# Transformer decoder layer: rotary differential self-attention, cross-attention and gated feed-forward

A Trainium2 kernel in raw Bass, and a series of changes to it. Each change is traced through the code, then its result is given.

Each stage runs a hardware loop over the batch in which every engine executes its own instruction stream, ordered by semaphores that a barrier clears at the end of each trip. In `attention`, two batch entries per trip give `NH` head groups of `TT = 4` steps each. The tensor engine computes early scores into two alternating `ps_s` banks, shifted scores into `ps_t`, and sums and outputs into `ps_l` and `ps_o`. The vector engine reads maxima and normalises, Activation takes exponentials and logarithms, gpsimd adds probability tiles, and SP gathers, feeds the maxima back and stores. The tables `uses` and `products` fix the order of the work on `ps_s` and on `ps_l` and `ps_o`, and their positions `use_at` and `product_at` give the counts that the waits on `scores_read` and `products_done` ask for.

## The inputs

The reference program's inputs, by name, type and shape:

~~~text
x: float32 [4, 512, 512]
ctx_1024: float32 [4, 512, 256]
L0_attn_Wq: float32 [512, 512]
L0_attn_Wk: float32 [512, 512]
L0_attn_Wv: float32 [512, 512]
L0_attn_Wo: float32 [512, 512]
L0_attn_lambda_q1: float32 [16]
L0_attn_lambda_k1: float32 [16]
L0_attn_lambda_q2: float32 [16]
L0_attn_lambda_k2: float32 [16]
L0_attn_gamma: float32 [32]
L0_xattn_Wq: float32 [512, 512]
L0_xattn_bq: float32 [512]
L0_xattn_Wk: float32 [256, 512]
L0_xattn_bk: float32 [512]
L0_xattn_Wv: float32 [256, 512]
L0_xattn_bv: float32 [512]
L0_xattn_Wkv_dca: float32 [256, 1024]
L0_xattn_bkv_dca: float32 [1024]
L0_xattn_qn_w: float32 [32]
L0_xattn_qn_b: float32 [32]
L0_xattn_kn_w: float32 [32]
L0_xattn_kn_b: float32 [32]
L0_xattn_kn_dca_w: float32 [32]
L0_xattn_kn_dca_b: float32 [32]
L0_xattn_Wo: float32 [512, 512]
L0_xattn_bo: float32 [512]
L0_ffn_wq_gate: int32 [1408, 512]
L0_ffn_s_gate: float32 [1408]
L0_ffn_wq_up: int32 [1408, 512]
L0_ffn_s_up: float32 [1408]
L0_ffn_wq_down: int32 [512, 1408]
L0_ffn_s_down: float32 [512]
~~~

## The kernel

This version passes the check below. Parts that the changes do not touch are left out, as marked.

~~~python
from contextlib import ExitStack
import concourse.bass as bass
from concourse import mybir
F32 = mybir.dt.float32
F32R = mybir.dt.float32r
I32 = mybir.dt.int32
ALU = mybir.AluOpType
ACT = mybir.ActivationFunctionType
AX_X = mybir.AxisListType.X
ENGINES = [mybir.EngineType.SP, mybir.EngineType.DVE, mybir.EngineType.Activation,
           mybir.EngineType.Pool, mybir.EngineType.PE]
P = 128
B, S, E = 4, 512, 512
H, HW = 16, 32
HD = HW // 2
PAIRS = HD // 2
CD, DCA = 256, 16
MAIN = S - DCA
HID = 1408
TT = S // P
EC = E // P
CC = CD // P
FC = HID // P
G = P // HW
ZERO_POINT = 128.0
LAMBDA_INIT = 0.8 - 0.6 * 2.718281828459045 ** (-0.3 * 12)
RMS_EPS, LN_EPS, HEAD_EPS = 1e-05, 1e-05, 1e-06
BATCHES = 2
LOOP_SEMS = 180
DMA = 16
LN_AND_EXP = "natural_log_exp_and_others"
def loop_over_batch(nc, ctx, names, build, batches=1):
    sems = {n: ctx.enter_context(nc.semaphore(n, num=LOOP_SEMS + i)) for i, n in enumerate(names)}
    with nc.Fori(0, B // batches) as b:
        with nc.Block() as block:
            build(block, b, sems)
        nc.multi_engine_barrier(ENGINES, sems_to_clear=range(LOOP_SEMS, LOOP_SEMS + len(names)))
class Banks:
    def __init__(self, order, tiles, sems):
        self.at = {key: i for i, key in enumerate(order)}
        self.tiles, self.sems = tiles, sems
    @staticmethod
    def names(count):
        return [f"bank_full{n}" for n in range(count)]
    def tile(self, key):
        return self.tiles[self.at[key] % len(self.tiles)]
    def full(self, key):
        return self.sems[f"bank_full{self.at[key] % len(self.tiles)}"]
    def round(self, key):
        return self.at[key] // len(self.tiles)
def three_products(pe, out, weights, moving, first, last):
    (w_hi, w_lo), (m_hi, m_lo) = weights, moving
    pe.matmul(out, w_hi, m_hi, start=first, stop=False)
    pe.matmul(out, w_hi, m_lo, start=False, stop=False)
    return pe.matmul(out, w_lo, m_hi, start=False, stop=last)
def split_weights(nc, ctx, name, sources, width, integers=False, centre=()):
    hi = ctx.enter_context(nc.sbuf_tensor(f"{name}_hi", [P, width * len(sources)], F32R))
    lo = ctx.enter_context(nc.sbuf_tensor(f"{name}_lo", [P, width * len(sources)], F32R))
    where = {}
    slots = 4
    with ExitStack() as inner:
        raw = inner.enter_context(nc.sbuf_tensor(f"{name}_raw", [P, slots, width], I32 if integers else F32))
        mean = inner.enter_context(nc.sbuf_tensor(f"{name}_mean", [P, slots, width // HW], F32))
        raw_in = [inner.enter_context(nc.semaphore(f"{name}_raw_in{n}")) for n in range(slots)]
        hi_done = inner.enter_context(nc.semaphore(f"{name}_hi_done"))
        lo_done = inner.enter_context(nc.semaphore(f"{name}_lo_done"))
        centred = inner.enter_context(nc.semaphore(f"{name}_centred"))
# ... lines 68 to 71 left out
            def _(sp):
                for n, (piece, src) in enumerate(sources):
                    if n >= slots:
                        sp.wait_ge(lo_done, n - slots + 1)
                    sp.dma_start(raw[:, n % slots, :], src).then_inc(raw_in[n % slots], DMA)
# ... lines 77 to 111 left out
def self_projections(nc, t, scratch):
    with ExitStack() as ctx:
        sources = [((m, k), t[m][k * P:(k + 1) * P, :]) for m in ("wq", "wk", "wv") for k in range(EC)]
        w = split_weights(nc, ctx, "w1", sources, E)
        sb = lambda n, shape, dt=F32: ctx.enter_context(nc.sbuf_tensor(n, shape, dt))
        trig = sb("trig", [P, 2, S])
        x_raw = sb("x_raw", [P, EC, S])
        x_hi, x_lo = sb("x_hi", [P, EC, S], F32R), sb("x_lo", [P, EC, S], F32R)
        products = sb("rope_products", [P, 2, 4, S])
        rotated = sb("rotated", [P, 2, 2 * S])
        parts = sb("parts", [P, 2, 2, 2 * S])
        v = sb("v_out", [P, TT, E])
        psum = [ctx.enter_context(nc.psum_tensor(f"ps1_{n}", [P, S], F32)) for n in range(8)]
        trig_in = ctx.enter_context(nc.semaphore("trig_in"))
        with nc.Block() as block:
            @block.sync
            def _(sp):
                sp.dma_start(trig[:, :, :], t["trig"]).then_inc(trig_in, DMA)
                sp.wait_ge(trig_in, DMA)
# ... lines 131 to 137 left out
        def build(block, b, sems):
# ... lines 139 to 157 left out
            def _(act):
# ... lines 159 to 161 left out
                def hi_part(n):
                    act.wait_ge(sems["rotated_ready"], n + 1)
                    if n >= 2:
                        act.wait_ge(sems[f"parts_out{n % 2}"], DMA * (n // 2))
                    act.activation(parts[:, n % 2, 0, :].bitcast(F32R), rotated[:, n % 2, :],
                                   ACT.Copy).then_inc(sems["hi_done"], 1)
                hi_part(0)
                hi_part(1)
                for n in range(TT):
                    act.wait_ge(bank.full(("v", n, 0)), bank.round(("v", n, 0)) + 1)
                    act.activation(v[:, n, :], bank.tile(("v", n, 0))[:, :], ACT.Copy).then_inc(sems["v_done"], 1)
# ... lines 173 to 175 left out
            def _(pool):
                for n in range(len(turns)):
                    pool.wait_ge(sems["products_ready"], n + 1)
                    if n >= 2:
                        pool.wait_ge(sems["hi_done"], n - 1)
                    pool.tensor_tensor(rotated[:, n % 2, 0:S], products[:, n % 2, 0, :], products[:, n % 2, 1, :],
                                       ALU.subtract)
                    pool.tensor_tensor(rotated[:, n % 2, S:2 * S], products[:, n % 2, 2, :],
                                       products[:, n % 2, 3, :], ALU.add).then_inc(sems["rotated_ready"], 1)
                    pool.wait_ge(sems["hi_done"], n + 1)
                    pool.wait_ge(sems["rotated_ready"], n + 1)
# ... lines 187 to 189 left out
            def _(dve):
# ... lines 191 to 195 left out
                for n, (m, j) in enumerate(turns):
# ... lines 197 to 200 left out
                    dve.tensor_tensor(products[:, n % 2, 0, :], bank.tile(even)[:, :], trig[:, 0, :], ALU.mult)
                    dve.tensor_tensor(products[:, n % 2, 2, :], bank.tile(even)[:, :], trig[:, 1, :],
                                      ALU.mult)
                    dve.wait_ge(bank.full(odd), bank.round(odd) + 1)
                    dve.tensor_tensor(products[:, n % 2, 1, :], bank.tile(odd)[:, :], trig[:, 1, :],
                                      ALU.mult)
                    dve.tensor_tensor(products[:, n % 2, 3, :], bank.tile(odd)[:, :], trig[:, 0, :],
                                      ALU.mult).then_inc(sems["products_ready"], 1)
            @block.tensor
            def _(pe):
                for i, key in enumerate(order):
# ... lines 212 to 214 left out
                    for k in range(EC):
# ... lines 216 to 219 left out
                        if m == "v":
                            xk = tuple(a[:, j * P:(j + 1) * P] for a in xk)
                            mm = three_products(pe, bank.tile(key)[:, :], xk, w["wv", k], k == 0, k == EC - 1)
                        else:
                            c = (2 * j + e) * P
                            wk = tuple(a[:, c:c + P] for a in w["w" + m, k])
                            mm = three_products(pe, bank.tile(key)[:, :], wk, xk, k == 0, k == EC - 1)
                    mm.then_inc(bank.full(key), 1)
        loop_over_batch(nc, ctx, names, build)
def attention(nc, t, scratch, kind):
    cross = kind == "cross"
    NHB = H // G if cross else 2 * H // G
    NH = BATCHES * NHB
    RW = HW if cross else HD
    SCALE = float(RW) ** -0.5
    BIAS = 96
    ROWS = BIAS + (4 if cross else 2)
    NK = MAIN if cross else S
    NM = 2 * 16 if cross else 16
    STEPS = NH * TT
    SLOTS, PB = 4, 4
    with ExitStack() as ctx:
        sb = lambda n, shape, dt=F32: ctx.enter_context(nc.sbuf_tensor(f"{kind}_{n}", shape, dt))
# ... lines 243 to 246 left out
        NV = TT + cross
# ... lines 248 to 265 left out
        ps_s = [ctx.enter_context(nc.psum_tensor(f"{kind}_ps_s{n}", [P, S], F32)) for n in range(2)]
        ps_t = [ctx.enter_context(nc.psum_tensor(f"{kind}_ps_t{n}", [P, 2 * S], F32)) for n in range(2)]
        ps_o = ctx.enter_context(nc.psum_tensor(f"{kind}_ps_o", [P, S], F32))
        ps_l = ctx.enter_context(nc.psum_tensor(f"{kind}_ps_l", [P, S], F32))
        sem = lambda n: ctx.enter_context(nc.semaphore(f"{kind}_{n}"))
        const_in, const_set, lam_in, lam_done = sem("const_in"), sem("const_set"), sem("lam_in"), sem("lam_done")
        with nc.Block() as block:
            @block.sync
            def _(sp):
                sp.dma_start(ident[:, :], t["ident"]).then_inc(const_in, DMA)
                sp.dma_start(head_mean[:, :], t["head_mean"]).then_inc(const_in, DMA)
                sp.dma_start(key_rows[BIAS:BIAS + 4, :], t["key_rows"]).then_inc(const_in, DMA)
                if not cross:
                    for n, name in enumerate(("lambda_q1", "lambda_k1", "lambda_q2", "lambda_k2")):
                        sp.dma_start(lam[:, n, :], t[name].partition_broadcast(P)).then_inc(lam_in, DMA)
# ... lines 281 to 289 left out
                    dve.wait_ge(const_in, 3 * DMA)
                    for n in range(SLOTS):
                        for u in range(4):
                            dve.tensor_copy(k_stack[BIAS:ROWS, n, u, :], key_rows[BIAS:ROWS, :])
                else:
                    dve.memset(k_stack[BIAS:ROWS, :, :, :].bitcast(F32), 1.0)
                    dve.wait_ge(lam_in, 5 * DMA)
                    for n in range(2):
                        dve.tensor_tensor(lam_work[:, n, :], lam[:, 2 * n, :], lam[:, 2 * n + 1, :],
                                          ALU.mult).then_inc(lam_done, 1)
                    dve.wait_ge(lam_done, 2)
                    dve.tensor_reduce(lam_sums[:, :], lam_work[:, 0:2, :], AX_X, ALU.add).then_inc(lam_done, 1)
                    dve.tensor_scalar(gamma[:, 1:2], gamma[:, 0:1], 1.0 - LAMBDA_INIT, None, ALU.mult)
                    dve.wait_ge(lam_done, 4)
                    dve.scalar_tensor_tensor(neg_lam[:, :], lam_work[:, 2, 1:2], -LAMBDA_INIT, lam_work[:, 2, 0:1],
                                             ALU.add, ALU.subtract)
            @block.scalar
            def _(act):
                if not cross:
                    act.wait_ge(lam_done, 3)
                    act.activation(lam_work[:, 2, 0:2], lam_sums[:, :], ACT.Exp).then_inc(lam_done, 1)
        def early(h):
            return [("scores", h, u, n) for u in range(4) for n in range(TT)]
        SHARE = (0, 6, 9, 12, 16)
        uses = {-1: early(0) + [("maxima", 0)] + early(1) + [("maxima", 1)]}
        for h in range(NH):
            for c in range(TT):
                u = []
                if c == 0 and 2 <= h + 1 < NH:
                    u.append(("maxima", h + 1))
                if h + 2 < NH:
                    u += early(h + 2)[SHARE[c]:SHARE[c + 1]]
                if not cross and c == 3 and h % 2 == 0 and h:
                    u.append(("rms", h // 2 - 1))
                uses[TT * h + c] = u
        uses[STEPS] = [] if cross else [("rms", NH // 2 - 1)]
        use_at = {key: i for i, key in enumerate(k for st in range(-1, STEPS + 1) for k in uses[st])}
        products = {st: [] for st in range(STEPS + 3)}
        for h in range(NH):
            for c, st in enumerate((2, 2, 3) if cross else (1, 2, 3)):
                products[TT * h + st].append(("pv", h, c))
            products[TT * h + TT] += [("sum_last", h), ("sum_first", h), ("pv", h, TT - 1)]
            if cross:
                products[TT * h + TT + 1] += [("dca_sum", h), ("dca", h)]
        product_at = {key: i for i, key in enumerate(k for st in range(STEPS + 3) for k in products[st])}
        results = [k for k in product_at if k[0] == "dca" or k[0] == "pv" and k[2] == TT - 1]
        result_at = {key: i for i, key in enumerate(results)}
        sum_of = {key: ("dca_sum" if key[0] == "dca" else "sum_first", key[1]) for key in results}
        names = ["v_in0", "v_in1", *(f"{n}{i}" for n in ("stack_in", "bias_in") for i in range(SLOTS)),
                 "scores_ready", "scores_read", "turned_hi", "shifted_ready",
                 "exp_done", "added", "products_done", "log_done", "inverse_done", "output_read",
                 "diff_done", "squares_done", "rms_log", "rms_done", "out_done",
                 "out_stored0", "out_stored1"]
        NOUTB = NHB if cross else NHB // 2
        NOUT = BATCHES * NOUTB
        assert BATCHES == 2
        NB = 4 if cross else 2
        def build(block, b, sems):
            stack_in = [sems[f"stack_in{n}"] for n in range(SLOTS)]
            bias_in = [sems[f"bias_in{n}"] for n in range(SLOTS)]
            out_stored = [sems[f"out_stored{n}"] for n in range(2)]
            def scratch_of(name, batch):
                rest = " ".join("defg"[:len(scratch[name].shape) - 1])
                return scratch[name].rearrange(f"(i j) {rest} -> i j {rest}", j=BATCHES)[bass.ds(b, 1), batch]
            @block.sync
            def _(sp):
                def gather(h):
                    if h >= SLOTS:
                        sp.wait_ge(sems["shifted_ready"], 2 * TT * (h - SLOTS + 1))
                    batch, hb = divmod(h, NHB)
                    for m, stack, kinds in (("q", q_stack, (0, 0, 1)), ("k", k_stack, (0, 1, 0))):
                        for term, part in enumerate(kinds):
                            if cross:
                                src = scratch_of("c" + m, batch)[:, part, hb]
                            else:
                                r0 = (hb % 4) * 4 * HD
                                src = scratch_of(m, batch)[:, part, hb // 4, r0:r0 + 4 * HD]
                            sp.dma_start(stack[term * RW:(term + 1) * RW, h % SLOTS, :, :].bitcast(F32),
                                         src.rearrange("a (c r) n -> r (a c) n", c=4)
                                         ).then_inc(stack_in[h % SLOTS], DMA)
                def bias(h):
                    sp.wait_ge(sems["scores_read"], use_at["maxima", h] + 1)
                    for n in range(NB):
                        part = (m_hi, m_lo)[n % 2]
                        sp.dma_start(
                            q_stack[BIAS + n:BIAS + n + 1, h % SLOTS, :, :].bitcast(F32)
                            .rearrange("a u (t n) -> a (u t) n", t=TT),
                            part[16 * (n // 2):16 * (n // 2) + 16, h % 2, :]).then_inc(bias_in[h % SLOTS], DMA)
                def store(g):
                    sp.wait_ge(sems["out_done"], g + 1)
                    batch, gb = divmod(g, NOUTB)
                    sp.dma_start(scratch_of("ctx" if cross else "attn", batch)[:, gb]
                                 .rearrange("a p n -> p (a n)"), out[:, g % 2, :]).then_inc(out_stored[g % 2], DMA)
                gather(0)
                gather(1)
                for batch in range(BATCHES):
                    sp.dma_start(v[:, batch, :, :].rearrange("p t n -> p (t n)"),
                                 scratch_of("cv" if cross else "v", batch).rearrange("a p n -> p (a n)")
                                 ).then_inc(sems[f"v_in{batch}"], DMA)
                gather(2)
                bias(0)
                gather(3)
                bias(1)
                for h in range(NH):
                    if h + SLOTS < NH:
                        gather(h + SLOTS)
                    if h + 2 < NH:
                        bias(h + 2)
                    if not cross and h % 2 and h > 1:
                        store(h // 2 - 1)
                    if cross and h:
                        store(h - 1)
                store(NOUT - 1)
                for n in range(2):
                    sp.wait_ge(out_stored[n], DMA * ((NOUT + 1 - n) // 2))
            @block.tensor
            def _(pe):
                def run(key):
                    i = use_at[key]
                    if i >= 2:
                        pe.wait_ge(sems["scores_read"], i - 1)
                    bank = ps_s[i % 2]
                    if key[0] == "scores":
                        _, h, u, n = key
                        if u == 0 and n == 0:
                            pe.wait_ge(stack_in[h % SLOTS], 6 * DMA * (h // SLOTS + 1))
                        pe.matmul(bank[:, :], q_stack[0:BIAS, h % SLOTS, u, n * P:(n + 1) * P],
                                  k_stack[0:BIAS, h % SLOTS, u, :], start=True, stop=True
                                  ).then_inc(sems["scores_ready"], 1)
                    elif key[0] == "maxima":
                        pe.wait_ge(sems["scores_read"], use_at["scores", key[1], 3, TT - 1] + 1)
                        pe.transpose(bank[0:NM, 0:P], neg_max[:, key[1] % 2, :], ident[:, :]
                                     ).then_inc(sems["scores_ready"], 1)
                    else:
                        pe.wait_ge(sems["squares_done"], key[1] + 1)
                        pe.matmul(bank[:, :], head_mean[:, :], mean_sq[:, 0, :], start=True, stop=True
                                  ).then_inc(sems["scores_ready"], 1)
                def shifted(st, pair):
                    h, c = divmod(st, TT)
                    if c == 0 and pair == 0:
                        pe.wait_ge(bias_in[h % SLOTS], NB * DMA * (h // SLOTS + 1))
                    e = 2 * st + pair
                    if e >= 2:
                        pe.wait_ge(sems["exp_done"], e - 1)
# ... lines 434 to 438 left out
                def product(key):
                    kind_of, h = key[:2]
                    batch, hb = divmod(h, NHB)
                    c = key[2] if kind_of == "pv" else TT - 1
                    sums = kind_of in ("sum_last", "sum_first", "dca_sum")
                    begins = kind_of in ("sum_last", "dca_sum", "dca") or kind_of == "pv" and c == 0
                    ends = kind_of in ("sum_first", "dca_sum", "dca") or kind_of == "pv" and c == TT - 1
                    if kind_of == "sum_first":
                        pe.wait_ge(sems["added"], 4 * (h + 1))
                        moving = partial[:, h % 2]
                    else:
                        pe.wait_ge(sems["exp_done"], 2 * (TT * h + c + 1))
                        moving = probs[:, (TT * h + c) % PB]
                    if kind_of == "pv" and hb == 0 and c == 0:
                        pe.wait_ge(sems[f"v_in{batch}"], DMA)
                    if begins:
                        former = result_at[("dca", h) if kind_of in ("dca", "dca_sum") else ("pv", h, TT - 1)]
                        if former:
                            pe.wait_ge(sems["log_done" if sums else "output_read"], former)
                    for u in range(4):
                        rows = slice(HW * u, HW * (u + 1))
                        if sums:
                            w = ones[:, :]
                            if cross and kind_of != "sum_first":
                                w = last_keys[:, 1 if kind_of == "dca_sum" else 0, :]
                        else:
                            head = 4 * hb + u if cross else G * (hb // 2) + u
                            w = v[:, batch, TT if kind_of == "dca" else c, head * HW:(head + 1) * HW]
                        mm = pe.matmul((ps_l if sums else ps_o)[rows, :], w, moving[:, u, :], start=begins, stop=ends)
                    mm.then_inc(sems["products_done"], 1)
                for key in uses[-1]:
                    run(key)
                for st in range(STEPS + 3):
                    early_ones = list(uses[st]) if st < STEPS else []
                    others = ([("shifted", pair) for pair in range(2)] if st < STEPS else []) + products[st]
                    for n, key in enumerate(others):
                        if key[0] == "shifted":
                            shifted(st, key[1])
                        else:
                            product(key)
                        for early_key in early_ones[n * len(early_ones) // len(others):
                                                    (n + 1) * len(early_ones) // len(others)]:
                            run(early_key)
                for key in uses[STEPS]:
                    run(key)
            @block.scalar
            def _(act):
                def inverse(key):
                    n = result_at[key]
                    if n:
                        act.wait_ge(sems["inverse_done"], n)
                    act.wait_ge(sems["products_done"], product_at[sum_of[key]] + 1)
                    act.activation(log_sum[:, :], ps_l[:, :], ACT.Ln).then_inc(sems["log_done"], 1)
                    act.wait_ge(sems["log_done"], n + 1)
                    if n:
                        act.wait_ge(sems["output_read"], n)
                    act.activation(inv_sum[:, :], log_sum[:, :], ACT.Exp, scale=-1.0).then_inc(sems["inverse_done"], 1)
                def rms(g):
                    act.wait_ge(sems["scores_read"], use_at["rms", g] + 1)
                    act.activation(mean_sq[:, 0, :], mean_sq[:, 1, :], ACT.Ln).then_inc(sems["rms_log"], 1)
                    act.wait_ge(sems["rms_log"], g + 1)
                    act.activation(mean_sq[:, 1, :], mean_sq[:, 0, :], ACT.Exp, scale=-0.5).then_inc(sems["rms_done"], 1)
                nc.scalar.preload_act_table_set(LN_AND_EXP)
                for st in range(STEPS + 3):
                    if st < STEPS:
                        for pair in range(2):
                            act.wait_ge(sems["shifted_ready"], 2 * st + pair + 1)
                            if st >= PB and pair == 0:
                                h, c = divmod(st - PB, TT)
                                last = ("dca", h) if cross and c == TT - 1 else ("pv", h, c)
                                act.wait_ge(sems["products_done"], product_at[last] + 1)
                                if c < TT - 1:
                                    act.wait_ge(sems["added"], 4 * h + (2 if c < 2 else 4))
                            act.activation(probs[:, st % PB, 2 * pair:2 * pair + 2, :].rearrange("p u n -> p (u n)"),
                                           ps_t[pair][:, :], ACT.Exp, scale=SCALE).then_inc(sems["exp_done"], 1)
                    for key in products[st]:
                        if key in result_at:
                            inverse(key)
                    if not cross and st % (2 * TT) == TT and 2 * TT < st < STEPS:
                        rms(st // (2 * TT) - 1)
                if not cross:
                    rms(NH // 2 - 1)
            @block.gpsimd
            def _(pool):
                for h in range(NH):
                    for c in (1, 2):
                        for pair in range(2):
                            st = TT * h + c
                            total = partial[:, h % 2, 2 * pair:2 * pair + 2, :]
                            pool.wait_ge(sems["exp_done"], 2 * st + pair + 1)
                            if c == 1 and h >= 2:
                                pool.wait_ge(sems["products_done"], product_at["sum_first", h - 2] + 1)
                            if c == 2:
                                pool.wait_ge(sems["added"], 4 * h + pair + 1)
                            pool.tensor_tensor(total, probs[:, (st - 1) % PB, 2 * pair:2 * pair + 2, :] if c == 1 else total,
                                               probs[:, st % PB, 2 * pair:2 * pair + 2, :], ALU.add
                                               ).then_inc(sems["added"], 1)
            @block.vector
            def _(dve):
                def read(key):
                    i = use_at[key]
                    bank = ps_s[i % 2]
                    dve.wait_ge(sems["scores_ready"], i + 1)
                    if key[0] == "scores":
                        _, h, u, n = key
                        if u == 0 and n == 0 and h >= 2:
                            dve.wait_ge(sems["scores_ready"], use_at["maxima", h - 2] + 1)
                        col = 4 * u + n
                        if cross:
                            dve.tensor_reduce(neg_max[:, h % 2, col:col + 1], bank[:, 0:NK], AX_X, ALU.max,
                                              negate=True)
                            red = dve.tensor_reduce(neg_max[:, h % 2, 16 + col:17 + col], bank[:, NK:S], AX_X,
                                                    ALU.max, negate=True)
                        else:
                            red = dve.tensor_reduce(neg_max[:, h % 2, col:col + 1], bank[:, :], AX_X, ALU.max,
                                                    negate=True)
                        red.then_inc(sems["scores_read"], 1)
                    elif key[0] == "maxima":
                        h = key[1]
                        if h >= 2:
                            dve.wait_ge(bias_in[(h - 2) % SLOTS], NB * DMA * ((h - 2) // SLOTS + 1))
                        dve.tensor_copy(m_hi[0:NM, h % 2, :].bitcast(F32R), bank[0:NM, 0:P]
                                        ).then_inc(sems["turned_hi"], 1)
                        dve.wait_ge(sems["turned_hi"], h + 1)
                        dve.tensor_tensor(m_lo[0:NM, h % 2, :].bitcast(F32R), bank[0:NM, 0:P],
                                          m_hi[0:NM, h % 2, :], ALU.subtract).then_inc(sems["scores_read"], 1)
                    else:
                        g = key[1]
                        if g:
                            dve.wait_ge(sems["out_done"], g)
                        dve.tensor_scalar(mean_sq[:, 1, :], bank[:, :], RMS_EPS, None, ALU.add
                                          ).then_inc(sems["scores_read"], 1)
                def normalise(key):
                    n = result_at[key]
                    dve.wait_ge(sems["inverse_done"], n + 1)
                    dve.wait_ge(sems["products_done"], product_at[key] + 1)
                    if n % 2 == 0:
                        if n:
                            dve.wait_ge(sems["out_done"] if cross else sems["diff_done"], n // 2)
                        dve.tensor_tensor(first[:, :], ps_o[:, :], inv_sum[:, :], ALU.mult
                                          ).then_inc(sems["output_read"], 1)
                        return
                    dve.tensor_tensor(diff[:, 0, :], ps_o[:, :], inv_sum[:, :], ALU.mult).then_inc(sems["output_read"], 1)
                def combine(key):
                    n = result_at[key]
                    g = n // 2
                    dve.wait_ge(sems["output_read"], n + 1)
                    if cross:
                        if g >= 2:
                            dve.wait_ge(out_stored[g % 2], DMA * (g // 2))
                        dve.tensor_tensor(out[:, g % 2, :], diff[:, 0, :], first[:, :], ALU.add
                                          ).then_inc(sems["out_done"], 1)
                        return
                    dve.scalar_tensor_tensor(diff[:, 1, :], diff[:, 0, :], neg_lam[:, 0:1], first[:, :],
                                             ALU.mult, ALU.add).then_inc(sems["diff_done"], 1)
                    dve.wait_ge(sems["diff_done"], g + 1)
                    if g:
                        dve.wait_ge(sems["rms_done"], g)
                    dve.tensor_tensor(mean_sq[:, 0, :], diff[:, 1, :], diff[:, 1, :], ALU.mult
                                      ).then_inc(sems["squares_done"], 1)
                def finish(g):
                    dve.wait_ge(sems["rms_done"], g + 1)
                    if g >= 2:
                        dve.wait_ge(out_stored[g % 2], DMA * (g // 2))
                    dve.scalar_tensor_tensor(out[:, g % 2, :], diff[:, 1, :], gamma[:, 1:2], mean_sq[:, 1, :],
                                             ALU.mult, ALU.mult).then_inc(sems["out_done"], 1)
                for key in uses[-1]:
                    read(key)
                for st in range(STEPS + 3):
                    finished = [key for key in products.get(st - 1, []) if key in result_at]
                    early_ones = list(uses[st]) if st < STEPS else []
                    for key in finished:
                        normalise(key)
                    for key in early_ones:
                        read(key)
                    for key in finished:
                        if result_at[key] % 2:
                            combine(key)
                    if not cross and st % (2 * TT) == TT + 1 and 2 * TT < st < STEPS:
                        finish(st // (2 * TT) - 1)
                for key in uses[STEPS]:
                    read(key)
                if not cross:
                    finish(NH // 2 - 1)
        if cross:
            last_keys = sb("last_keys", [P, 2, HW])
            masks = sb("masks", [P, 2])
            mask_in, mask_set = sem("mask_in"), sem("mask_set")
            with nc.Block() as block:
                @block.sync
                def _(sp):
                    sp.dma_start(masks[:, :], t["masks"]).then_inc(mask_in, DMA)
                @block.vector
                def _(dve):
                    dve.wait_ge(mask_in, DMA)
                    for n in range(2):
                        dve.tensor_scalar(last_keys[:, n, :], ones[:, :], masks[:, n:n + 1], None, ALU.mult)
        loop_over_batch(nc, ctx, names, build, BATCHES)
def middle(nc, t, scratch):
    with ExitStack() as ctx:
        sources = [(("wo", k), t["wo"][k * P:(k + 1) * P, :]) for k in range(EC)]
        sources += [(("xwq", k), t["xwq"][k * P:(k + 1) * P, :]) for k in range(EC)]
        for m in ("xwk", "xwv"):
            sources += [((m, k), t[m][k * P:(k + 1) * P, :]) for k in range(CC)]
        for m, c in (("xwk_dca", 0), ("xwv_dca", E)):
            sources += [((m, k), t["xwkv_dca"][k * P:(k + 1) * P, c:c + E]) for k in range(CC)]
        centre = [p for p, _ in sources if p[0] in ("xwq", "xwk", "xwk_dca")]
        w = split_weights(nc, ctx, "w3", sources, E, centre=centre)
        sb = lambda n, shape, dt=F32: ctx.enter_context(nc.sbuf_tensor(f"m_{n}", shape, dt))
        DEPTH = 4
        a_raw = sb("a_raw", [P, EC, S])
        y_hi, y_lo = sb("y_hi", [P, EC, S], F32R), sb("y_lo", [P, EC, S], F32R)
        c_raw = sb("c_raw", [P, CC, S])
        c_hi, c_lo = sb("c_hi", [P, CC, S], F32R), sb("c_lo", [P, CC, S], F32R)
        x_in = sb("x_in", [P, TT, E])
        centred = sb("centred", [P, DEPTH, S])
# ... lines 655 to 669 left out
        psum = [ctx.enter_context(nc.psum_tensor(f"ps3_{n}", [P, S], F32)) for n in range(8)]
        const_in = ctx.enter_context(nc.semaphore("m_const_in"))
        bias_ready = ctx.enter_context(nc.semaphore("m_bias_ready"))
# ... lines 673 to 684 left out
            def _(dve):
                dve.memset(eps[:, 0:1], LN_EPS)
                dve.memset(eps[:, 1:2], HEAD_EPS)
                dve.wait_ge(bias_ready, 1)
                dve.tensor_copy(bias[:, :, :].rearrange("p n k -> p (n k)"), psum[0][:, 0:3 * EC])
            @block.tensor
            def _(pe):
                pe.wait_ge(const_in, 8 * DMA)
                pe.matmul(psum[0][:, 0:3 * EC], centring[:, :], bias_raw[:, :, :].rearrange("p n k -> p (n k)"),
                          start=True, stop=True).then_inc(bias_ready, 1)
# ... lines 695 to 702 left out
        def build(block, b, sems):
# ... lines 704 to 706 left out
            def full(eng, key):
                eng.wait_ge(bank.full(key), bank.round(key) + 1)
# ... lines 709 to 733 left out
            def _(act):
# ... lines 735 to 741 left out
                def centre(n):
# ... lines 743 to 746 left out
                    ps = bank.tile((m, j))
# ... lines 748 to 761 left out
                def inverse(n):
                    m, j = heads[n]
                    full(act, (m + "var", j))
                    if n >= DEPTH:
                        act.wait_ge(sems["scaled_done"], n - DEPTH + 1)
                    ps = bank.tile((m + "var", j))
                    act.activation(scale[:, n % DEPTH, :], ps[:, :], ACT.Ln, bias=eps[:, 1:2]
                                   ).then_inc(sems["head_log"], 1)
                    act.wait_ge(sems["head_log"], n + 1)
                    act.activation(scale[:, n % DEPTH, :], scale[:, n % DEPTH, :], ACT.Exp, scale=-0.5
                                   ).then_inc(sems["scale_done"], 1)
                def hi_part(n):
                    act.wait_ge(sems["normed_done"], n + 1)
                    if n >= 2:
                        act.wait_ge(parts_out[n % 2], n // 2 * DMA)
                    act.activation(parts[:, n % 2, 0, :].bitcast(F32R), normed[:, n % 2, :], ACT.Copy
                                   ).then_inc(sems["hi_done"], 1)
# ... lines 779 to 784 left out
                for k in range(EC):
                    full(act, ("turn", k))
                    act.activation(y_hi[:, k, :], bank.tile(("turn", k))[:, :], ACT.Copy).then_inc(sems["y_hi_done"], 1)
# ... lines 788 to 808 left out
            def _(pool):
                for n in range(len(heads)):
                    pool.wait_ge(sems["normed_done"], n + 1)
                    pool.wait_ge(sems["hi_done"], n + 1)
                    pool.tensor_tensor(parts[:, n % 2, 1, :].bitcast(F32R), normed[:, n % 2, :],
                                       parts[:, n % 2, 0, :], ALU.subtract).then_inc(sems["lo_done"], 1)
            @block.vector
            def _(dve):
# ... lines 817 to 829 left out
                for n in range(TT):
                    full(dve, ("wo", n))
                    dve.tensor_tensor(z[:, n, :], bank.tile(("wo", n))[:, :], x_in[:, n, :], ALU.add
# ... lines 833 to 861 left out
                for n in range(TT + 1):
# ... lines 863 to 867 left out
                    dve.tensor_tensor(v[:, n % 2, :], bank.tile(key)[:, :], bv[:, n // TT, :], ALU.add
# ... lines 869 to 873 left out
                for k in range(EC):
                    full(dve, ("turn", k))
                    dve.wait_ge(sems["y_hi_done"], k + 1)
                    dve.tensor_tensor(y_lo[:, k, :], bank.tile(("turn", k))[:, :], y_hi[:, k, :].bitcast(F32),
# ... lines 878 to 881 left out
            def _(pe):
                for key in order:
                    m, j = key
                    ps = bank.tile(key)
# ... lines 886 to 935 left out
def ffn(nc, t, scratch):
    with ExitStack() as ctx:
# ... lines 938 to 942 left out
        sb = lambda n, shape, dt=F32: ctx.enter_context(nc.sbuf_tensor(f"f_{n}", shape, dt))
# ... lines 944 to 954 left out
        ps_y = [ctx.enter_context(nc.psum_tensor(f"ps5_y{n}", [P, S], F32)) for n in range(TT)]
        ps_h = [ctx.enter_context(nc.psum_tensor(f"ps5_h{n}", [P, S], F32)) for n in range(4)]
        const_in = ctx.enter_context(nc.semaphore("f_const_in"))
        with nc.Block() as block:
            @block.sync
            def _(sp):
                sp.dma_start(ident[:, :], t["ident"]).then_inc(const_in, DMA)
                sp.dma_start(bo[:, :], t["xbo"].partition_broadcast(P)).then_inc(const_in, DMA)
                sp.dma_start(s_down[:, :], t["sd"].partition_broadcast(P)).then_inc(const_in, DMA)
                sp.dma_start(s_up[:, :, :], t["s_up"]).then_inc(const_in, DMA)
                sp.wait_ge(const_in, 4 * DMA)
            @block.vector
            def _(dve):
                dve.memset(eps[:, :], LN_EPS)
# ... lines 969 to 973 left out
        def build(block, b, sems):
            bank = Banks(order, ps_h, sems)
            def full(eng, key):
                eng.wait_ge(bank.full(key), bank.round(key) + 1)
# ... lines 978 to 988 left out
            def _(pool):
                pool.wait_ge(sems["x_in"], DMA)
                for n in range(TT):
                    pool.tensor_tensor(x_in[:, n, :], x_in[:, n, :], bo[:, :], ALU.add).then_inc(sems["biased"], 1)
            @block.scalar
            def _(act):
# ... lines 995 to 997 left out
                def inverse(turn):
                    act.wait_ge(sems["moments_done"], TT * (turn + 1))
                    act.activation(log_var[:, :], moments[:, :, 1], ACT.Ln, bias=eps[:, 0:1]
                                   ).then_inc(sems["log_done"], 1)
                    act.wait_ge(sems["log_done"], turn + 1)
                    act.activation(rstd[:, :], log_var[:, :], ACT.Exp, scale=-0.5).then_inc(sems["rstd_done"], 1)
                inverse(0)
                for k in range(EC):
                    full(act, ("turn", k))
                    act.activation(y_hi[:, k, :], bank.tile(("turn", k))[:, :], ACT.Copy).then_inc(sems["y_hi_done"], 1)
                for c in range(FC):
# ... lines 1009 to 1011 left out
                    act.activation(silu[:, :], bank.tile(("wg", c))[:, :], ACT.Silu, scale=s_up[:, 0, c:c + 1]
# ... lines 1013 to 1019 left out
            def _(dve):
# ... lines 1021 to 1027 left out
                def norm(turn, n):
                    dve.wait_ge(sems["z_done"], TT * turn + n + 1)
                    dve.bn_stats(stats[:, n, :], z[:, n, :]).then_inc(sems["stats_done"], 1)
                    dve.wait_ge(sems["stats_done"], TT * turn + n + 1)
                    dve.bn_aggr(moments[:, n, :], stats[:, n, :]).then_inc(sems["moments_done"], 1)
                def scale(turn, done):
                    dve.wait_ge(sems["moments_done"], TT * (turn + 1))
                    dve.wait_ge(sems["rstd_done"], turn + 1)
                    for n in range(TT):
                        dve.tensor_scalar(x_in[:, n, :], z[:, n, :], moments[:, n, 0:1], rstd[:, n:n + 1],
                                          ALU.subtract, ALU.mult).then_inc(done, 1)
# ... lines 1039 to 1044 left out
                for k in range(EC):
                    full(dve, ("turn", k))
                    dve.wait_ge(sems["y_hi_done"], k + 1)
                    dve.tensor_tensor(y_lo[:, k, :], bank.tile(("turn", k))[:, :], y_hi[:, k, :].bitcast(F32),
                                      ALU.subtract).then_inc(sems["y_lo_done"], 1)
                for c in range(FC):
# ... lines 1051 to 1055 left out
                    dve.scalar_tensor_tensor(hidden[:, c % 2, :], bank.tile(("wu", c))[:, :], s_up[:, 1, c:c + 1],
# ... lines 1057 to 1070 left out
            def _(pe):
# ... lines 1072 to 1079 left out
                for k in range(EC):
                    ps = bank.tile(("turn", k))
# ... lines 1082 to 1096 left out
                for c in range(FC):
                    for i, m in enumerate(("wg", "wu")):
# ... lines 1099 to 1105 left out
                        for k in range(EC):
# ... lines 1107 to 1109 left out
                            mm = three_products(pe, bank.tile(key)[:, :], wk, (y_hi[:, k, :], y_lo[:, k, :]),
# ... lines 1111 to 1116 left out
def build(nc, t):
    scratch = {}
    for name, shape in (("q", (B, 2, 2, 2 * P, S)), ("k", (B, 2, 2, 2 * P, S)), ("v", (B, P, TT * E)),
                        ("attn", (B, EC, P, S)), ("x1", (B, S, E)), ("cq", (B, 2, EC, P, S)),
                        ("ck", (B, 2, EC, P, S)), ("cv", (B, P, (TT + 1) * E)), ("ctx", (B, EC, P, S))):
        scratch[name] = nc.dram_tensor(f"scratch_{name}", shape, F32).ap()
# ... lines 1123 to 1127 left out
def rope_order(np):
    f = np.arange(E).reshape(2, 2, G, 2, PAIRS, 2)
    return f.transpose(0, 5, 1, 3, 2, 4).reshape(E)
def kernel(**inputs):
# ... lines 1132 to 1139 left out
    arrays = {
# ... lines 1141 to 1149 left out
        "gamma": np.tile(a["L0_attn_gamma"], G)[:, None],
        "head_bias": np.stack([v.reshape(EC, P).T for v in head_biases], 1),
        "head_affine": np.stack([np.tile(a["L0_xattn_" + n], G) for n in
# ... lines 1153 to 1159 left out
    arrays["trig"] = np.tile(np.stack([np.cos(phase), np.sin(phase)], 1), (P // PAIRS, 1, 1)).astype(f)
# ... lines 1161 to 1168 left out
    t = {n: nc.dram_tensor(f"in_{n}", v.shape, mybir.dt.from_np(v.dtype), kind="ExternalInput").ap()
         for n, v in arrays.items()}
    t["out"] = nc.dram_tensor("result", (B, S, E), F32, kind="ExternalOutput").ap()
# ... lines 1172 to 1175 left out
~~~

## The check

Each version is built for the chip and then run in the instruction-level simulator with its race detector on. The run must end, and the outputs must be finite and agree with the reference within bounds. A version can fail by a data race (a PSUM bank conflict among them), a semaphore race, a deadlock, NaN or inf, wrong values, a read of memory that it has not written, or a refusal by the build. The simulator fills memory that was never written with NaN and refuses most reads of bytes that still belong to an earlier tile.

## Change 1, to the kernel above

~~~diff
--- before.py
+++ after.py
@@ -514,7 +514,7 @@
                     for key in products[st]:
                         if key in result_at:
                             inverse(key)
-                    if not cross and st % (2 * TT) == TT and 2 * TT < st < STEPS:
+                    if not cross and st % (2 * TT) == TT and TT < st < STEPS:
                         rms(st // (2 * TT) - 1)
                 if not cross:
                     rms(NH // 2 - 1)
@@ -614,7 +614,7 @@
                     for key in finished:
                         if result_at[key] % 2:
                             combine(key)
-                    if not cross and st % (2 * TT) == TT + 1 and 2 * TT < st < STEPS:
+                    if not cross and st % (2 * TT) == TT + 1 and TT < st < STEPS:
                         finish(st // (2 * TT) - 1)
                 for key in uses[STEPS]:
                     read(key)
~~~

The change replaces the lower bound `2 * TT < st` with `TT < st` in the guards under which the Activation stream calls `rms` and the vector stream calls `finish`. Two things are to be checked: whether the guard on `rms` selects each group exactly once from group 0, and whether every `finish(g)` has a non-negative `g`, so that `out_done` counts only groups whose `diff` and `mean_sq` are written.

With `TT = 4`, `st % (2 * TT) == TT` picks steps 4, 12, 20 and on to 60. The bound `TT < st` still excludes 4, so Activation calls `rms(0)` at step 12 through `rms(6)` at step 60, and `rms(NH // 2 - 1)` adds group 7 after the loop. Each group is selected once, and that place holds.

The guard on `finish` asks for remainder 5, and step 5 satisfies `4 < 5`. The argument there is `5 // 8 - 1`, which is -1. `finish(-1)` waits for `rms_done` to be at least 0, which holds at once. Its first input is `diff[:, 1, :]`, the row that `combine` fills. The first odd result is `("pv", 1, 3)` in `products[8]`, so that `combine` runs at step 9. In the first trip, step 5 reads the row of `diff` before it has been written.

The extra `out_done` is a second fault: the eighth increment comes from `finish(6)`, so `store(7)` may copy group 5. That lies at the end of the trip, after the unwritten read.

Verdict: it reads memory that it has not written, or goes out of bounds.

Result: the version read memory that it had not written, or went out of bounds.

~~~text
RuntimeError: Attempt to read data for sbuf tensor self_diff (id: 39) accessed memory that's uninitialized
~~~

## Change 2, to the kernel above

~~~diff
--- before.py
+++ after.py
@@ -319,7 +319,7 @@
                     u.append(("maxima", h + 1))
                 if h + 2 < NH:
                     u += early(h + 2)[SHARE[c]:SHARE[c + 1]]
-                if not cross and c == 3 and h % 2 == 0 and h:
+                if not cross and c == 2 and h % 2 == 0 and h:
                     u.append(("rms", h // 2 - 1))
                 uses[TT * h + c] = u
         uses[STEPS] = [] if cross else [("rms", NH // 2 - 1)]
@@ -328,9 +328,9 @@
         for h in range(NH):
             for c, st in enumerate((2, 2, 3) if cross else (1, 2, 3)):
                 products[TT * h + st].append(("pv", h, c))
-            products[TT * h + TT] += [("sum_last", h), ("sum_first", h), ("pv", h, TT - 1)]
+            products[TT * h + TT] += [("pv", h, TT - 1), ("sum_last", h), ("sum_first", h)]
             if cross:
-                products[TT * h + TT + 1] += [("dca_sum", h), ("dca", h)]
+                products[TT * h + TT + 1] += [("dca", h), ("dca_sum", h)]
         product_at = {key: i for i, key in enumerate(k for st in range(STEPS + 3) for k in products[st])}
         results = [k for k in product_at if k[0] == "dca" or k[0] == "pv" and k[2] == TT - 1]
         result_at = {key: i for i, key in enumerate(results)}
@@ -395,7 +395,7 @@
                         gather(h + SLOTS)
                     if h + 2 < NH:
                         bias(h + 2)
-                    if not cross and h % 2 and h > 1:
+                    if not cross and h % 2 == 0 and h:
                         store(h // 2 - 1)
                     if cross and h:
                         store(h - 1)
@@ -505,7 +505,7 @@
                             act.wait_ge(sems["shifted_ready"], 2 * st + pair + 1)
                             if st >= PB and pair == 0:
                                 h, c = divmod(st - PB, TT)
-                                last = ("dca", h) if cross and c == TT - 1 else ("pv", h, c)
+                                last = ("pv", h, c) if c < TT - 1 else ("dca_sum" if cross else "sum_last", h)
                                 act.wait_ge(sems["products_done"], product_at[last] + 1)
                                 if c < TT - 1:
                                     act.wait_ge(sems["added"], 4 * h + (2 if c < 2 else 4))
@@ -514,7 +514,7 @@
                     for key in products[st]:
                         if key in result_at:
                             inverse(key)
-                    if not cross and st % (2 * TT) == TT and 2 * TT < st < STEPS:
+                    if not cross and st % (2 * TT) == 3 and st > 3 and st < STEPS:
                         rms(st // (2 * TT) - 1)
                 if not cross:
                     rms(NH // 2 - 1)
@@ -614,7 +614,7 @@
                     for key in finished:
                         if result_at[key] % 2:
                             combine(key)
-                    if not cross and st % (2 * TT) == TT + 1 and 2 * TT < st < STEPS:
+                    if not cross and st % (2 * TT) == 3 and 3 < st < STEPS:
                         finish(st // (2 * TT) - 1)
                 for key in uses[STEPS]:
                     read(key)
~~~

The change issues the `rms` matmul, Activation's `rms`, `finish` and `store` earlier, puts `pv` and `dca` ahead of their sums, and renames the product awaited before `probs` is overwritten. Two things are to be checked: whether that awaited product follows every matmul reading the `probs` slot, and whether Activation can raise `rms_done` for `finish` at the same step without later vector work.

`PB` equals `TT`, so step `4h + c` fills `probs` slot `c`. Slots 0 to 2 are read by `("pv", h, c)` and by gpsimd, and Activation awaits that product and `added`. Slot 3 is read by `("pv", h, 3)` and `sum_last`, and in cross also by `dca` and `dca_sum`; `sum_first` reads `partial`. In self the new indices are 6h+3 for `pv`, 6h+4 for `sum_last` and 6h+5 for `sum_first`, and the wait asks for 6h+5. In cross, `dca_sum` is the last of eight. The Trainium skill's page "TensorE: Matmul & The Clock Gate" states that matmuls complete in program order, so either count covers every reader.

Group 0's `rms` matmul is now use 80, read by the vector stream in step 10. In step 11 Activation needs both shifted products and `scores_read` 81, then raises `rms_done`. The tensor stream puts only use 81 between those products, and it waits for `scores_read` 80. All of this is supplied through step 10, ahead of `finish(0)` in step 11. Groups 1 to 6 repeat this eight steps apart, and group 7 keeps its place after the loop. Up to `store(5)`, `store(g)` follows `bias(2g + 4)`, whose maxima are read after `finish(g)`; no gather or bias stands behind the last two stores. In cross, `dca` now waits for `output_read` before `dca_sum` is issued, but the `normalise` that supplies it needs only `("pv", h, 3)` and `("sum_first", h)`, both issued a step earlier.

Verdict: it passes the check.

Result: the version passed the check.

## Change 3, to the kernel above

~~~diff
--- before.py
+++ after.py
@@ -614,12 +614,8 @@
                     for key in finished:
                         if result_at[key] % 2:
                             combine(key)
-                    if not cross and st % (2 * TT) == TT + 1 and 2 * TT < st < STEPS:
-                        finish(st // (2 * TT) - 1)
                 for key in uses[STEPS]:
                     read(key)
-                if not cross:
-                    finish(NH // 2 - 1)
         if cross:
             last_keys = sb("last_keys", [P, 2, HW])
             masks = sb("masks", [P, 2])
~~~

The change removes both calls of `finish` from the vector stream, the one inside the step loop and the one after it, leaving the function defined. Two things are to be checked: whether `out_done` reaches the counts that `store` and the `rms` branch of `read` await when `cross` is false, and whether `out[:, g % 2, :]` is written for each group before `store(g)` copies it to `scratch`.

The increments of `out_done` stand in `combine`, under `if cross:`, and in `finish`. With `cross` false the first is skipped, and the diff deletes both calls of the second, so the count stays 0. The read of `("rms", 0)` has `g = 0` and skips its wait. `("rms", 1)` is use 119, read at step 19, and there `dve.wait_ge(sems["out_done"], g)` asks for 1. The vector stream waits for an increment that no stream of the self-attention loop contains.

`out[:, g % 2, :]` is the output of the deleted `finish` in self, but `store(0)` first waits for `out_done` 1. SP therefore stops there and copies nothing unwritten.

The other streams follow. `scores_read` stays at 119. In step 20 the tensor stream issues use 120 and both shifted products, then use 121 awaits `scores_read` 120. `products_done` remains 27, since `("pv", 4, 2)` has index 26. Activation's `inverse(("pv", 4, 3))` awaits 29, for `("sum_first", 4)`. With Activation held, gpsimd gets no exponential of step 21. No stream can move, so the run does not end.

Verdict: it deadlocks.

Result: the version deadlocked.

~~~text
DeadlockException: Deadlock detected!
simulate(): machine quiescent with 7 timeline(s) still parked — deadlock:
  Core 0: DVE waits for an instruction of its own.
  The program has branches, so an instruction said to be still to come may never run.
  Core 0: DVE is stuck at I-3396 (TensorScalarPtr, kernel.py:569): out_done (Sem204) is 0 and must be >= 1. DVE I-6486 (TensorTensor, kernel.py:589) would add 1, but comes 558 instructions after this wait, on the same engine; 7 more instructions would add to it.
  Core 0: PE is stuck at I-1453 (EventSemaphore, just before kernel.py:416): scores_read (Sem191) is 119 and must be >= 120. DVE I-3114 (TensorReduce, kernel.py:553) adds 1 on each pass of its loop, and DVE is stuck in that loop at I-3396; 415 more instructions would add to it.
[cut]
~~~
